# A change to a kernel

A Trainium2 kernel in raw Bass. Each change is traced through the code before it is run; then its result is given, and at the end why.

## The inputs

From the reference program:

~~~python
kernel_name = 'mk_gnn_resnorm_d2_gnn_r32_6052f0'
~~~

The reference program's inputs, by name, type and shape:

~~~text
x: float32 [3125, 128]
src: int32 [103125]
dst: int32 [103125]
edge_attr_20: float32 [103125, 20]
edge_weight: float32 [103125]
L0_gnn_W_in: float32 [128, 128]
L0_gnn_b_in: float32 [128]
L0_gnn_Wf1: float32 [20, 128]
L0_gnn_bf1: float32 [128]
L0_gnn_Wf2: float32 [128, 128]
L0_gnn_bf2: float32 [128]
L0_gnn_Wo1: float32 [128, 128]
L0_gnn_bo1: float32 [128]
L0_gnn_Wo2: float32 [128, 128]
L0_gnn_bo2: float32 [128]
L1_gnn_W1_w: float32 [128, 128]
L1_gnn_W1_b: float32 [128]
L1_gnn_W2_w: float32 [128, 128]
L1_gnn_W2_b: float32 [128]
L1_gnn_Watt_w: float32 [128, 128]
L1_gnn_Watt_b: float32 [128]
L1_gnn_a: float32 [256, 1]
~~~

## The kernel

This version passes the check below. Parts that the changes do not touch are left out, as marked.

~~~python
import math
from contextlib import ExitStack
import concourse.bass as bass
from concourse import mybir
F32 = mybir.dt.float32
BF16 = mybir.dt.bfloat16
I32 = mybir.dt.int32
I16 = mybir.dt.int16
U8 = mybir.dt.uint8
ALU = mybir.AluOpType
ACT = mybir.ActivationFunctionType
AX = mybir.AxisListType.X
P = 128
N, D = 3125, 128
NB = -(-N // P)
NP = NB * P
CB = 5
NC = NB // CB
CN = CB * P
Q = 126
QN = NB * Q
CQ = CB * Q
E, RBF = 103125, 20
WG = 1024
# ... lines 25 to 30 stand in the diff
PAD_DST = 4095
MR = D + 2
W = 6
KT = 3
NK = QN // W
NPAIR = NK * KT
NKT = Q // W
TP = NKT * KT
GB = 3
GP = GB * KT
KW = NB * W
OR = 2
YARD = 17536
SC = 7
TGR = NKT // GB
MAXP = -(-SC * P // KT) - 1
CS_HIGH, CS_LOW, CS_RUN, CS_UNDER, CS_BELOW, CS_PASSES = 9, 10, 11, 13, 14, 19
ROUND = 12582912.0
HG = 5
HB = NB // HG
WN = 42
NWIN = -(-NP // WN)
RW = D + 1
GS = (0, 21, 42, 60, 70, 80, 87, 94, NG)
NS = len(GS) - 1
KS = (8, 8, 7, 4, 4, 3, 3, 3)
LOOPS = [(max(0, (GS[s] * WG * N // E - 16) // P), min(NB, (GS[s + 1] * WG * N // E + 16) // P + 1)) for s in range(NS)]
LOOPS[NS - 1] = (NB - CB, NB)
KF = [[KS[s] + (LOOPS[s][0] <= w < LOOPS[s][1]) for w in range(NB)] for s in range(NS)]
KM = max(KS) + 1
SEG = [g * TG for g in GS]
TS = [SEG[s + 1] - SEG[s] for s in range(NS)]
TB = -(-NT // P)
RB = (0, 32, *range(P, NT, P), NT)
NRB = len(RB) - 1
OBS = [-(-NB // (512 // (RB[b + 1] - RB[b]))) for b in range(NRB)]
R2 = 32 + NB
RMAX = 24
NH = NG * 2
XR = 4
BR = 8
QT, QT_LATE = 7, 9
LATE = 2 * NG - 14
LAG, LEAD = 8, 5
LAG_END, LEAD_END = 6, 3
LN2 = 0.6931471805599453
EPS = 1e-5
SLOPE = 0.2
# ... lines 79 to 84 left out
def build(nc, a, out):
    ctx = ExitStack()
    with ctx:
# ... lines 88 to 95 left out
        table = [dram(f"edge_rows{s}", [(TS[s] + KS[s] + 1) * P, RW]) for s in range(NS)]
        h_table = dram("h_table", [NP, 3 * D], BF16)
        h_rows = h_table.rearrange("n (k d) -> (n k) d", d=D)
        dst16 = dram("dst16", [EP], I16)
        cf_parts = dram("cf_parts", [3, TQ * D], BF16)
        c_tab = dram("c_tab", [NB, P, NB, Q])
        m_tab = dram("m_tab", [NB, P, NB, Q], U8)
        passed = sem("passed")
        def stand_alone(eng):
            eng.sem_inc(passed, 1)
        ps_v = ctx.enter_context(nc.psum_tensor("ps_v", [P, 2, 512], F32))
        ps_wh = ctx.enter_context(nc.psum_tensor("ps_wh", [P, 2, 2, 512], F32))
        ps_d = ctx.enter_context(nc.psum_tensor("ps_d", [P, 2, 512], F32))
        ps_all = [ps_wh[:, k // 2, k % 2, :] for k in range(4)] + [ps_d[:, 0, :], ps_d[:, 1, :], ps_v[:, 0, :]]
        ps_v_flat = ps_v[:, :, :].rearrange("p a n -> p (a n)")
        ps_d_flat = ps_d[:, :, :].rearrange("p a n -> p (a n)")
        ident = sb("ident", [P, P])
        iota_i = sb("iota_i", [P, P], I32)
        iota_f = sb("iota_f", [P, P])
        pcol_i = sb("pcol_i", [P, 1], I32)
        pcol = sb("pcol", [P, 1])
        third = sb("third", [P, 1])
        pmod = sb("pmod", [P, 1])
        ones = sb("ones", [P, P])
        ones_row = sb("ones_row", [1, 512])
        ones3 = sb("ones3", [P, P], BF16)
        neg_ln2 = sb("neg_ln2", [P, 1])
        w_in = sb("w_in", [P, D])
        wf1 = sb("wf1", [P, D])
        wf2 = sb("wf2", [P, D])
        wo1 = sb("wo1", [P, D])
        wo2 = sb("wo2", [P, D])
        w1x = sb("w1x", [P, MR])
        w2 = sb("w2", [P, D])
        watt_t = sb("watt_t", [P, D])
        att2 = sb("att2", [P, 2])
        att_sum = sb("att_sum", [P, 1])
        batt = sb("batt", [P, 1])
        bo1 = sb("bo1", [P, 1])
        bf2 = sb("bf2", [1, D])
        bo2 = sb("bo2", [1, D])
        b1x = sb("b1x", [1, MR])
        b2 = sb("b2", [P, 1])
        c2row = sb("c2row", [1, D])
        cf_row = sb("cf_row", [1, D])
        cf_left = sb("cf_left", [1, D])
        cf_split = sb("cf_split", [1, 3, TQ, D], BF16)
        cf3 = sb("cf3", [P, TQ * D], BF16)
        wa2b = sb("wa2b", [P, P])
        agg_t = sb("agg_t", [P, NP])
# ... lines 146 to 154 stand in the diff
        LATE_AT = [w * LK + max(0, w - (NB - CB)) for w in range(NB + 1)]
        LATE_K = [KF[NS - 1][w] for w in range(NB)]
        CHUNK_K = [LATE_K[c * CB] for c in range(NC)]
        assert LATE_AT[NB] == LATE_TILES and all(LATE_K[w] == CHUNK_K[w // CB] for w in range(NB))
        late = yard[:, 0:LATE_TILES * RW].rearrange("p (t d) -> p t d", d=RW)
        late_in = sems("late_in", NC)
        def last_base(eng, w):
            return value(eng, last_bases[0:1, w:w + 1], TS[NS - 1] * P)
        def load_late(eng, base, w):
            return eng.dma_start(late[:, LATE_AT[w]:LATE_AT[w] + LATE_K[w], :],
                                 table[NS - 1][bass.ds(base, LATE_K[w] * P), :].rearrange("(k p) d -> p k d", p=P)
                                 ).then_inc(late_in[w // CB], 16)
        edges = ctx.enter_context(ExitStack())
        def held(name, shape, dt=F32):
            return edges.enter_context(nc.sbuf_tensor(name, shape, dt))
        win_i = held("win_i", [P, NWIN], I32)
        win_off = held("win_off", [P, NWIN])
        src_col = held("src_col", [P, NT], I32)
        lo_f = held("lo_f", [P, NT])
        pos = held("pos", [P, NT], I32)
        bases = held("bases", [1, NS * NB], I32)
        bases_f = held("bases_f", [1, NS * NB])
        tot_row = held("tot_row", [1, NS * NB])
        tot_all = held("tot_all", [P, NS * NB])
        rounds = held("rounds", [1, 1], I32)
        passes = held("passes", [1, 1], I32)
        slot = held("slot", [P, NS, KM])
        away = held("away", [P, NS, NB, KM])
        w_col = held("w_col", [P, NT])
        dst_lo = held("dst_lo", [NG, 1])
        dst_hi = held("dst_hi", [NG, 1])
        lo_row = held("lo_row", [1, NG])
        span = held("span", [1, NG])
        span_max = held("span_max", [1, 1])
        reached = held("reached", [1, NWIN])
        extra = held("extra", [1, 1])
        top = held("top", [1, 1])
        base_row = held("base_row", [1, NG])
        ctrl = held("ctrl", [1, NG + 2], I32)
        base_b = held("base_b", [P, NG])
        base_p = held("base_p", [P, NG])
        def window(first, w):
            start = nc.s_assert_within((first + w * WN) * 3, 0, (NP - WN) * 3, skip_runtime_bounds_check_because=(
                "base_row is at most NP - WN * (number of windows)"))
            return bass.ds(start, 3 * WN)
        def off_slots():
            for s in range(NS):
                k = KS[s] + 1
                ins = nc.vector.tensor_tensor(away[:, s, :, 0:k], slot[:, s, 0:k].unsqueeze(1).to_broadcast([P, NB, k]),
# ... lines 204 to 206 left out
        def need(eng, s, count):
            if not isinstance(count, int) or count > 0:
                eng.wait_ge(s, count)
        def value(eng, ap, hi, lo=0):
            return eng.value_load(ap, min_val=lo, max_val=hi)
# ... lines 212 to 231 left out
        plot, after = plots(0)
        win1 = plot([P, NB, NT], BF16, 2)
        tri_bf = plot([P, P], BF16, 2)
        sel_w = plot([R2, NB, P], BF16, 2)
        first_2 = plot([R2, NT], BF16, 2)
        early, _ = plots(after[0])
        lo_in = early([NG, WG], I32)
        hi_in = early([NG, WG], I32)
        own = plot([P, NB, P])
        lo_i = plot([P, NT], I32)
# ... lines 242 to 249 left out
        plot, after = plots(0)
# ... lines 251 to 259 left out
        plot, after = plots(shared)
# ... lines 261 to 292 left out
        plot, after = plots(shared)
# ... lines 294 to 313 left out
        def tiles_of(b):
            return b * P, min(P, NT - b * P)
# ... lines 316 to 320 left out
        def own_product(b, k, bank):
            t0, n = span_of(b)
            w0, nw = own_windows(b, k)
            nc.tensor.matmul(bank[:, 0:nw * n], tri_bf[:], win1[:, w0:w0 + nw, t0:t0 + n], start=True, stop=False,
                             skip_group_check=True)
            for w in range(w0, w0 + nw):
                mm = nc.tensor.matmul(bank[:, (w - w0) * n:(w - w0 + 1) * n], sel_w[:, w, :], first_2[:, t0:t0 + n],
                                      start=False, stop=True, skip_group_check=True)
            return mm
        def own_picked(b, k, bank):
            t0, n = span_of(b)
            w0, nw = own_windows(b, k)
            return nc.vector.tensor_tensor(own[:, w0:w0 + nw, 0:n], bank[:, 0:nw * n].rearrange("p (w t) -> p w t", t=n),
                                           win1[:, w0:w0 + nw, t0:t0 + n], ALU.mult)
        def own_place(b):
            t0, n = span_of(b)
            return nc.vector.tensor_reduce(pos_f[:, 0:n], own[:, :, 0:n].rearrange("p w t -> p t w"), AX, ALU.add)
        def place(b):
            t0, n = span_of(b)
            return nc.vector.tensor_copy(pos[:, t0:t0 + n], pos_f[:, 0:n])
        with ExitStack() as prep:
# ... lines 342 to 348 left out
            zero = tmp("zero", [P, KM * RW])
            flat_dst = tmp("flat_dst", [P, NT], I32)
            flat_dst16 = tmp("flat_dst16", [P, NT], I16)
            hi_i = tmp("hi_i", [P, NT], I32)
            hi_bf = tmp("hi_bf", [P, NT], BF16)
            ones_col = tmp("ones_col", [P, 1], BF16)
            before_w = tmp("before_w", [NB, 2, 32])
            tile_n = tmp("tile_n", [P, TB, R2])
            tile_nt = tmp("tile_nt", [R2, NT])
            run_n = tmp("run_n", [R2, NT])
            seg_base = tmp("seg_base", [R2, NS])
            first_n = tmp("first_n", [R2, NT])
            first_i = lo_i[0:R2, :]
            part_i = hi_i[0:R2, :]
            RK_PREP = 13
            consts_in = sem("consts_in")
            src_in = sem("src_in")
            flat_moved = sem("flat_moved")
            x_in = sem("x_in")
            range_in = sem("range_in")
            range_fill = sem("range_fill")
            wrote = sem("wrote")
            cf_back = sem("cf_back")
            pool_made = sem("pool_made")
            zero_made = sem("zero_made")
            agg_zero = sem("agg_zero")
            w1x_zero = sem("w1x_zero")
            flat_cast = sem("flat_cast")
            h_mm = sem("h_mm")
            h_here = sem("h_here")
            h_hi = sem("h_hi")
            h_rest = sem("h_rest")
            h_mid = sem("h_mid")
            h_lo = sem("h_lo")
            small = sem("small")
            small_mm = sem("small_mm")
            cf_ready = sem("cf_ready")
            made = sem("r_made")
            rk = sem("rk")
            rank_mm = sem("rank_mm")
            def h3(c):
                return h3_end if c == NC - 1 else h3_most[:, c * CB:(c + 1) * CB, :]
            def h_bank(c):
                return (ps_v_flat, ps_wh[:, 1, :, :].rearrange("p a n -> p (a n)"))[c % 2][:, 0:CN]
            block = prep.enter_context(nc.Block())
            row = lambda ap: ap.rearrange("(a n) -> a n", a=1)
            col = lambda ap: ap.rearrange("(n a) -> n a", a=1)
            dst_rows = a["dst_row"].rearrange("(g n) -> g n", g=NG)
            tail = E - (NG - 1) * WG
            @block.sync
            def _(sp):
                sp.dma_start(x_t[:], a["x_t"]).then_inc(x_in, 16)
                sp.dma_start(w_in[:], a["L0_gnn_W_in"]).then_inc(x_in, 16)
                sp.dma_start(b_in_b[:], a["L0_gnn_b_in"].partition_broadcast(P)).then_inc(x_in, 16)
                sp.wait_ge(range_fill, 2)
                for t in (lo_in, hi_in):
                    sp.dma_start(t[0:NG - 1, :], dst_rows[0:NG - 1, :]).then_inc(range_in, 16)
                    sp.dma_start(t[NG - 1:NG, 0:tail], dst_rows[NG - 1:NG, 0:tail]).then_inc(range_in, 16)
# ... lines 407 to 414 stand in the diff
                sp.wait_ge(flat_cast, 1)
                sp.dma_start(dst16.rearrange("(p t) -> p t", p=P), flat_dst16[:]).then_inc(flat_moved, 16)
                sp.wait_ge(flat_moved, 32)
                for i in range(2):
                    sp.dma_start(dst_bc[0:3 * WN, i, :],
                                 dst16[i * WG:(i + 1) * WG].partition_broadcast(3 * WN)).then_inc(dst_in[i], 16)
                def store_h(c):
                    sp.wait_ge(h_lo, c + 1)
                    sp.dma_start(h_table[c * CN:(c + 1) * CN, :].rearrange("(b p) f -> p b f", p=P),
                                 h3(c)).then_inc(h_end_out if c == NC - 1 else wrote, 16)
                for c in range(NC - 2):
                    store_h(c)
                sp.wait_ge(cf_ready, 3)
                sp.dma_start(cf_parts, cf_split[:, :, :, :].rearrange("a k c d -> a k (c d)")).then_inc(cf_back, 16)
                store_h(NC - 2)
                sp.wait_ge(cf_back, 16)
                sp.wait_ge(w1x_zero, 4)
                sp.dma_start(cf3[0:3, :], cf_parts).then_inc(cf_back, 16)
                store_h(NC - 1)
                sp.wait_ge(small, 14)
                sp.wait_ge(wrote, 16 * (NS + NC - 1))
                sp.wait_ge(cf_back, 32)
            CONST_LOADS = [
                (wf2[:], a["L0_gnn_Wf2"]), (bf2[:], row(a["L0_gnn_bf2"])),
                (wo1[:], a["L0_gnn_Wo1"]), (bo1[:], col(a["L0_gnn_bo1"])),
                (wo2[:], a["L0_gnn_Wo2"]), (bo2[:], row(a["L0_gnn_bo2"])),
                (watt_t[:], a["watt_t"]), (batt[:], col(a["L1_gnn_Watt_b"])), (att2[:], a["att2"]),
                (w2[:], a["L1_gnn_W2_w"]), (b2[:], col(a["L1_gnn_W2_b"])),
            ]
            n_consts = len(CONST_LOADS) + 5
            @block.scalar
            def _(act):
                act.dma_start(src_col[:], a["src_col"]).then_inc(src_in, 16)
                for dst, src in CONST_LOADS:
                    act.dma_start(dst, src).then_inc(consts_in, 16)
                act.dma_start(w_col[:], a["w_col"]).then_inc(consts_in, 16)
                act.wait_ge(w1x_zero, 3)
                act.dma_start(wf1[0:RBF, :], a["L0_gnn_Wf1"]).then_inc(consts_in, 16)
                act.dma_start(wf1[RBF:RBF + 1, :], row(a["L0_gnn_bf1"])).then_inc(consts_in, 16)
                act.dma_start(w1x[:, 0:D], a["L1_gnn_W1_w"]).then_inc(consts_in, 16)
                act.dma_start(b1x[:, 0:D], row(a["L1_gnn_W1_b"])).then_inc(consts_in, 16)
                def split_cf(k):
                    act.wait_ge(small, 14 + k)
                    left = (cf_row, cf_left, cf_left)[k]
                    nc.scalar.activation(cf_split[:, k, :, :], left[:].unsqueeze(1).to_broadcast([1, TQ, D]),
                                         ACT.Copy).then_inc(cf_ready, 1)
                def high_h(c):
                    act.wait_ge(h_here, c + 1)
# ... lines 463 to 483 left out
            def _(pool):
                nc.gpsimd.memset(zero[:], 0.0).then_inc(zero_made, 1)
# ... lines 486 to 515 left out
            def _(pe):
# ... lines 517 to 529 left out
                for b in range(TB):
                    t0, n = tiles_of(b)
                    for w in range(NB):
                        mm = nc.tensor.matmul(ps_d[0:n, 0, b * 64 + w:b * 64 + w + 1], win1[:, w, t0:t0 + n], ones_col[:],
# ... lines 534 to 538 left out
                nc.tensor.matmul(r[0:1, 0:NG], dst_lo[:], ident[0:NG, 0:NG], start=True, stop=True)
                nc.tensor.matmul(r[0:1, P:P + NG], dst_hi[:], ident[0:NG, 0:NG], start=True,
                                 stop=True).then_inc(small_mm, 1)
                pe.wait_ge(rk, 4)
                for b in range(TB):
                    t0, n = tiles_of(b)
                    mm = nc.tensor.matmul(ps_d_flat[0:R2, t0:t0 + n], tile_n[0:n, b, :], ident[0:n, 0:n], start=True,
# ... lines 546 to 564 left out
                nc.tensor.matmul(r[:, 256:256 + NG], ones_row[:, 0:P], base_row[:], start=True,
# ... lines 566 to 589 left out
            def _(dve):
# ... lines 591 to 604 left out
                        dve.wait_ge(h_rest, c - 1)
                    nc.vector.tensor_tensor(h_sum[:, c % 2, :, :], h_bank(c).rearrange("p (b d) -> p b d", d=D),
                                            b_in_b[:].unsqueeze(1).to_broadcast([P, CB, D]), ALU.add).then_inc(h_here, 1)
                def rest_h(c):
                    dve.wait_ge(h_here, c + 1)
                    dve.wait_ge(h_hi, c + 1)
                    if c >= 2:
                        dve.wait_ge(h_mid, c - 1)
                        dve.wait_ge(h_lo, c - 1)
                    nc.vector.tensor_tensor(h_left[:, c % 2, :, :], h_sum[:, c % 2, :, :],
                                            h3(c)[:, :, 0:D], ALU.subtract).then_inc(h_rest, 1)
                def last_h(c):
                    dve.wait_ge(h_mid, c + 1)
                    dve.wait_ge(h_rest, c + 1)
                    nc.vector.tensor_tensor(h3(c)[:, :, 2 * D:3 * D], h_left[:, c % 2, :, :],
                                            h3(c)[:, :, D:2 * D], ALU.subtract).then_inc(h_lo, 1)
                nc.vector.memset(lo_in[:], N - 1).then_inc(range_fill, 1)
                nc.vector.memset(hi_in[:], 0).then_inc(range_fill, 1)
                nc.vector.memset(w1x[:], 0.0).then_inc(w1x_zero, 1)
                nc.vector.memset(b1x[:], 0.0).then_inc(w1x_zero, 1)
                nc.vector.memset(wf1[:], 0.0).then_inc(w1x_zero, 1)
                nc.vector.memset(cf3[:], 0.0).then_inc(w1x_zero, 1)
                nc.vector.memset(ones[:], 1.0)
                nc.vector.memset(ones3[:], 1.0)
                nc.vector.memset(ones_row[:], 1.0)
                link(nc.vector.memset(neg_ln2[:], -LN2))
                dve.wait_ge(pool_made, 5)
                nc.vector.tensor_copy(iota_f[:], iota_i[:])
                nc.vector.tensor_copy(win_off[:], win_i[:])
                link(nc.vector.tensor_copy(pcol[:], pcol_i[:]))
                nc.vector.tensor_scalar(third[:], pcol[:], 1.0 / 3, -1.0 / 3, ALU.mult, ALU.add)
                dve.wait_ge(src_in, 16)
                rank_link(nc.vector.tensor_scalar(hi_i[:], src_col[:], 7, None, ALU.logical_shift_right))
                rank_link(nc.vector.tensor_copy(hi_bf[:], hi_i[:]))
                for w in range(NB):
                    ins = nc.vector.tensor_scalar(win1[:, w, :], hi_bf[:], float(w), None, ALU.is_equal)
                rank_link(ins)
                dve.wait_ge(x_in, 48)
                rows_h(0)
                dve.wait_ge(range_in, 64)
                link(nc.vector.tensor_reduce(dst_lo[:], lo_in[:], AX, ALU.min))
                link(nc.vector.tensor_reduce(dst_hi[:], hi_in[:], AX, ALU.max))
                rows_h(1)
                dve.wait_ge(flat_moved, 16)
                nc.vector.tensor_copy(flat_dst16[:], flat_dst[:]).then_inc(flat_cast, 1)
                dve.wait_ge(consts_in, 16 * n_consts)
                link(nc.vector.tensor_tensor(att_sum[:], att2[:, 0:1], att2[:, 1:2], ALU.add))
                assert done[0] == 5
                rest_h(0)
# ... lines 654 to 660 stand in the diff
                rank_link(ins)
                assert ranked[0] == 4
                rest_h(1)
                last_h(0)
                last_h(1)
                dve.wait_ge(small_mm, 1)
                r = ps_wh[:, 0, 1, :]
                link(nc.vector.tensor_copy(lo_row[:], r[0:1, 0:NG]))
                link(nc.vector.tensor_tensor(span[:], r[0:1, P:P + NG], lo_row[:], ALU.subtract))
                link(nc.vector.tensor_reduce(span_max[:], span[:], AX, ALU.max))
                link(nc.vector.tensor_scalar(reached[:, 1:NWIN], win_off[0:1, 1:NWIN], span_max[:, 0:1], None, ALU.is_le))
                link(nc.vector.tensor_reduce(extra[:], reached[:, 1:NWIN], AX, ALU.add))
                link(nc.vector.tensor_scalar(top[:], extra[:], -float(WN), float(NP - WN), ALU.mult, ALU.add))
                nc.vector.tensor_scalar(ctrl[:, NG:NG + 1], extra[:], 1.0, None, ALU.add)
                nc.vector.tensor_copy(ctrl[:, NG + 1:NG + 2], extra[:])
                link(nc.vector.tensor_scalar(base_row[:], lo_row[:], top[:, 0:1], None, ALU.min))
                link(nc.vector.tensor_copy(ctrl[:, 0:NG], base_row[:]))
                assert done[0] == 13
                dve.wait_ge(rank_mm, 2)
                nc.vector.tensor_copy(tile_nt[:, 0:512], ps_d[0:R2, 0, :])
                rank_link(nc.vector.tensor_copy(tile_nt[:, 512:NT], ps_d[0:R2, 1, 0:NT - 512]))
                for s in range(NS):
                    t = slice(SEG[s], SEG[s + 1])
                    ins = nc.vector.tensor_tensor_scan(run_n[:, t], tile_nt[:, t], tile_nt[:, t], 0.0, ALU.add, ALU.max)
                rank_link(ins)
                assert ranked[0] == 6
                dve.wait_ge(small_mm, 2)
                s = ps_wh[:, 0, 0, :]
                link(nc.vector.tensor_copy(cf_row[:], s[0:1, 0:D]))
                assert done[0] == 14
                nc.vector.tensor_copy(w1x[:, MR - 1:MR], s[:, 256:257])
                nc.vector.tensor_copy(b1x[:, D:D + 1], ones_row[:, 0:1])
                nc.vector.tensor_copy(b1x[:, MR - 1:MR], s[0:1, 260:261])
                nc.vector.tensor_scalar(wa2b[:], ones[:], s[:, 257:258], None, ALU.mult)
                nc.vector.tensor_copy(c2row[:], s[0:1, D:2 * D])
                rows_h(2)
                rest_h(2)
                dve.wait_ge(cf_ready, 1)
                link(nc.vector.tensor_tensor(cf_left[:], cf_row[:], cf_split[:, 0, 0, :], ALU.subtract))
                dve.wait_ge(rank_mm, 3)
                rank_link(nc.vector.tensor_copy(seg_base[:], ps_d[0:R2, 0, 0:NS]))
                assert ranked[0] == 7
                for s in range(NS):
                    t = slice(SEG[s], SEG[s + 1])
                    ins = nc.vector.scalar_tensor_tensor(first_n[:, t], run_n[:, t], seg_base[:, s:s + 1], tile_nt[:, t],
                                                         ALU.add, ALU.subtract)
                rank_link(ins)
                rank_link(nc.vector.tensor_copy(first_i[:], first_n[:]))
# ... lines 709 to 730 left out
                link(nc.vector.tensor_copy(base_b[:], ps_wh[:, 0, 1, 256:256 + NG]))
# ... lines 732 to 741 left out
        with ExitStack() as conv:
# ... lines 743 to 748 left out
            h_edge = tmp("h_edge", [P, 2, TQ, D])
            x_rows = tmp("x_rows", [P, XR, TQ, RW])
            conv_end = tmp("conv_end", [1, 1])
            pos_now = tmp("pos_now", [P, XR, TQ], I32)
            back = tmp("back", [P, BR, KM, RW])
# ... lines 754 to 764 left out
            lo_put = sem("lo_put")
            x_done = sem("x_done")
# ... lines 767 to 773 left out
            g_put = sem("g_put")
            g_room = sem("g_room")
# ... lines 776 to 807 left out
            while n < len(WINDOWS):
                size = QT_LATE if k >= LATE else QT
                room_left, pieces = size, []
                while room_left and n < len(WINDOWS):
                    s, w = WINDOWS[n]
                    if k < min(2 * GS[s + 1] + (LAG_END if s == NS - 2 else LAG), NH):
# ... lines 814 to 841 left out
            C_LAST = NH - 12
            MID = NH // 2
            BANKS = [(0, 7), (7, 14), (14, 21), (21, 25)]
# ... lines 845 to 862 left out
            def pair_products(b, done):
                t0, t1 = BANKS[b]
                o = slice(t0 * TP, t1 * TP)
                n = (t1 - t0) * TP
# ... lines 867 to 879 left out
            def keys(b):
                t0, t1 = BANKS[b]
                n = t1 - t0
                return nc.vector.tensor_tensor(
                    key2[:, t0 * TP:t1 * TP, :].rearrange("p (b k) u -> p b k u", k=KT),
                    ps_d[:, 0, 0:n * TP].rearrange("p (b k) -> p b k", k=KT).unsqueeze(3).to_broadcast(
                        [P, n * NKT, KT, 2]),
                    blk_key[:, t0 * NKT:t1 * NKT].unsqueeze(2).unsqueeze(3).to_broadcast([P, n * NKT, KT, 2]),
                    ALU.subtract)
            def los(b):
                t0, t1 = BANKS[b]
                n = (t1 - t0) * TP
                return nc.scalar.activation(lo2[:, t0 * TP:t1 * TP, :],
# ... lines 893 to 914 left out
            def base_of(eng, s, w):
                at = w + s * NB
                return value(eng, bases[0:1, bass.ds(at, 1)], TS[s] * P)
            def sources(s, base, k):
                return table[s][bass.ds(base, k * P), :].rearrange("(k p) d -> p k d", p=P)
            block = steps.enter_context(nc.Block())
            @block.sync
            def _(sp):
# ... lines 923 to 926 left out
                n_win = value(sp, ctrl[0:1, NG:NG + 1], NWIN, 1)
# ... lines 928 to 930 left out
                def load_back(n):
                    s, w = WINDOWS[n]
                    if w == 0:
                        all_added(sp, 2 * GS[s + 1])
# ... lines 935 to 948 left out
                def one_window(groups):
                    loaded, stored = at["loaded"], at["stored"]
                    for i in groups:
# ... lines 952 to 957 left out
                        if i + 2 < NG:
# ... lines 959 to 972 left out
                def more_windows():
# ... lines 974 to 980 left out
                    with sp.Fori(0, NG) as i:
                        sp.wait_ge(x_done, i + 1)
# ... lines 983 to 987 left out
                        with sp.Fori(0, n_win) as w:
                            sp.wait_ge(win_used, i * n_win + w + 1)
                            sp.dma_start(h_win[:, 0, :], h_rows[window(first, w), :]).then_inc(g_win, 16)
                def whole_round(n, segments=NS):
                    for s in range(segments):
                        with sp.Fori(0, NB) as w:
                            base = base_of(sp, s, w)
                            sp.dma_start(back[:, 0, 0:KS[s], :], sources(s, base, KS[s])).then_inc(m_in, 16)
                            sp.wait_ge(m_out, n + w + (s * NB + 1))
                            stand_alone(sp)
                def more_rounds(count, first):
                    with sp.Fori(0, count) as r:
# ... lines 1000 to 1004 left out
                with sp.If(n_win > 1):
                    more_windows()
                    sp.wait_ge(g_room, NG + 1)
# ... lines 1008 to 1013 left out
                with sp.If(n_win < 2):
                    sp.wait_ge(rk, RK_ALL)
                    n_round = value(sp, rounds[0:1, 0:1], RMAX + 1, 1)
                    one_window(range(MID // 2, NG))
                    rest_of_window()
                    with sp.If(n_round > 1):
                        sp.wait_ge(back_out, len(SETS))
                        all_added(sp, NH)
# ... lines 1022 to 1024 left out
                with sp.If(n_pass > 1):
                    with sp.Fori(1, n_pass) as k:
                        sp.wait_ge(l_key, k * len(BANKS))
                        stand_alone(sp)
                        with sp.Fori(0, NB) as t:
# ... lines 1030 to 1042 left out
                all_added(sp, NH)
# ... lines 1044 to 1046 left out
            def _(pe):
                n_win = value(pe, ctrl[0:1, NG:NG + 1], NWIN, 1)
# ... lines 1049 to 1052 left out
                def gather(j, bank, rows, first_window):
                    for q in range(TQ):
# ... lines 1055 to 1058 left out
                def second(j):
                    for q in range(TQ):
# ... lines 1061 to 1068 left out
                def rows_part(k):
                    i, j = k // 2, k % 2
                    if k >= 2:
                        pe.wait_ge(x_done, k - 1)
# ... lines 1073 to 1141 left out
                def one_window(halves):
                    for k in halves:
                        if k < NH:
# ... lines 1145 to 1148 left out
                        if k + 2 < NH:
# ... lines 1150 to 1160 left out
                def more_windows():
# ... lines 1162 to 1164 left out
                    pe.sem_inc(win_used, 1)
                    with pe.Fori(0, NG) as i:
                        pe.wait_ge(g_in, i * 32 + 32)
                        pe.wait_ge(x_done, i + 1)
# ... lines 1169 to 1176 left out
                        with pe.Fori(1, n_win) as w:
# ... lines 1178 to 1184 left out
                def whole_round(n, segments=NS):
                    for s in range(segments):
                        with pe.Fori(0, NB) as w:
                            pe.wait_ge(m_one, n + w + (s * NB + 1))
                            for k in range(KS[s]):
                                mm = nc.tensor.matmul(acc(0), back[:, 0, k, 0:D], wide_one[:, k, :], start=k == 0,
                                                      stop=k == KS[s] - 1)
                            mm.then_inc(m_mm, 1)
                def more_rounds(count, first):
                    with pe.Fori(0, count) as r:
# ... lines 1195 to 1212 left out
                pe.wait_ge(h_copied, NH)
                with pe.If(n_pass > 1):
                    with pe.Fori(1, n_pass) as k:
# ... lines 1216 to 1224 left out
                        with pe.Fori(0, NB) as t:
# ... lines 1226 to 1229 left out
            def _(act):
                n_win = value(act, ctrl[0:1, NG:NG + 1], NWIN, 1)
# ... lines 1232 to 1239 left out
                def weighted_h(j, bank, t):
                    for q in range(TQ):
# ... lines 1242 to 1267 left out
                def put_lo(r, at):
                    return nc.scalar.activation(x_rows[:, r, :, D:RW], lo_f[:, at].rearrange("p (q a) -> p q a", a=1),
                                                ACT.Copy)
                def one_window(halves):
                    for k in halves:
                        if k == 0:
                            softplus(1, 0)
                        if k % 2 == 0 and k + 4 < NH:
                            load_f(k // 2 + 2)
                        if k < NH:
                            act.wait_ge(win_used, k + 1)
                            if k % 2 and k + 4 < NH:
                                load_dst(k // 2 + 2)
                            if k >= 2:
                                act.wait_ge(x_done, k - 1)
                            weighted_h(k % 2, 0, lambda q: slice(k * TQ + q, k * TQ + q + 1)).then_inc(h_copied, 1)
                            if k >= XR:
                                act.wait_ge(added[k % XR], k // XR * TQ * 16)
                            if k == 0:
                                act.wait_ge(lo_made, 2)
                            put_lo(k % XR, slice(k * TQ, (k + 1) * TQ)).then_inc(lo_put, 1)
# ... lines 1289 to 1292 left out
                        if k + 2 < NH:
# ... lines 1294 to 1300 left out
                def more_windows():
                    act.wait_ge(lo_made, 2)
                    count_all()
                    with act.Fori(0, NG) as i:
# ... lines 1305 to 1307 left out
                        act.wait_ge(g_room, i + 1)
                        stand_alone(act)
                        for j in range(2):
                            weighted_h(j, j, lambda q: bass.ds(i * TG + j * TQ + q, 1)).then_inc(h_copied, 1)
                            put_lo(j, bass.ds(i * TG + j * TQ, TQ)).then_inc(lo_put, 1)
# ... lines 1313 to 1320 left out
                with act.If(n_pass > 1):
                    with act.Fori(1, n_pass) as k:
# ... lines 1323 to 1326 left out
            def _(dve):
                n_win = value(dve, ctrl[0:1, NG:NG + 1], NWIN, 1)
# ... lines 1329 to 1335 left out
                def product(j, r):
                    return nc.vector.tensor_tensor(x_rows[:, r, :, 0:D],
                                                   ps_wh[:, j, 0, :].rearrange("p (q d) -> p q d", d=D),
                                                   h_edge[:, j, :, :], ALU.mult)
                def places(r, at):
                    return nc.vector.tensor_copy(pos_now[:, r, :], pos[:, at])
# ... lines 1342 to 1352 left out
                def products(k):
                    if k >= XR:
                        dve.wait_ge(added[k % XR], k // XR * TQ * 16)
                    dve.wait_ge(h_copied, k + 1)
                    dve.wait_ge(wh_done, k + 1)
                    product(k % 2, k % XR).then_inc(x_done, 1)
# ... lines 1359 to 1506 left out
                def rest_of_tables():
# ... lines 1508 to 1514 left out
                    nc.vector.tensor_copy(last_away[:, :, :], away[:, NS - 1, :, 0:KS[NS - 1] + 1])
                    for s in range(NS):
                        ins = nc.vector.tensor_scalar(share[:, s * NB:(s + 1) * NB], tot_row[:, s * NB:(s + 1) * NB],
                                                      1.0 / (KS[s] * P), None, ALU.mult)
                    table_link(ins)
                    for s in range(NS):
                        w0, w1 = LOOPS[s]
                        ins = nc.vector.tensor_scalar(share[:, s * NB + w0:s * NB + w1], share[:, s * NB + w0:s * NB + w1],
                                                      -1.0 / KS[s], None, ALU.add)
# ... lines 1524 to 1534 left out
                def one_window(halves):
                    for k in halves:
# ... lines 1537 to 1542 left out
                        if k + 1 < NH:
# ... lines 1544 to 1548 left out
                        if k < NH:
# ... lines 1550 to 1566 left out
                def more_windows():
# ... lines 1568 to 1573 left out
                    dve.sem_inc(x_done, 1)
                    with dve.Fori(0, NG) as i:
# ... lines 1576 to 1581 left out
                        with dve.Fori(0, n_win) as w:
# ... lines 1583 to 1585 left out
                        dve.wait_ge(g_room, i + 1)
                        dve.wait_ge(h_copied, i * 2 + 2)
                        stand_alone(dve)
                        for j in range(2):
                            places(j, bass.ds(i * TG + j * TQ, TQ))
                            ins = product(j, j)
                        ins.then_inc(x_done, 1)
                def whole_round(n, segments=NS):
                    for s in range(segments):
                        with dve.Fori(0, NB) as w:
                            dve.wait_ge(m_in, (n + w + s * NB) * 16 + 16)
                            off_window(back_lo[:, 0, 0:KS[s]],
                                       away[:, s, bass.ds(w, 1), 0:KS[s]].rearrange("p a k -> p (a k)"),
                                       back[:, 0, 0:KS[s], D]).then_inc(m_off, 1)
                            dve.wait_ge(m_off, n + w + (s * NB + 1))
                            compare(wide_one[:, 0:KS[s], :], back_lo[:, 0, 0:KS[s]], KS[s],
# ... lines 1602 to 1605 left out
                def past(s, cols, k):
                    nc.vector.tensor_scalar(tot_all[:, cols], tot_all[:, cols], -float(k * P), None, ALU.add)
                    return nc.vector.tensor_scalar(bases_f[:, cols], bases_f[:, cols], float(k * P), float(TS[s] * P),
                                                   ALU.add, ALU.min)
                def more_rounds(count, first):
                    with dve.Fori(0, count) as r:
                        for s in range(NS):
                            ins = past(s, slice(s * NB, (s + 1) * NB), KS[s])
# ... lines 1614 to 1647 left out
                with dve.If(n_pass > 1):
                    with dve.Fori(1, n_pass) as k:
                        dve.wait_ge(l_out, k * (NB * 32) - NB * 32)
                        nc.vector.tensor_scalar(tile_of[:, :, :], tile_of[:, :, :], float(KT), None,
                                                ALU.add).then_inc(l_pick, 1)
                        dve.wait_ge(l_pick, k * 2 - 1)
                        picks().then_inc(l_pick, 1)
                        for b in range(len(BANKS)):
                            dve.wait_ge(l_pair, k * len(BANKS) + (b + 1 - len(BANKS)))
                            keys(b).then_inc(l_key, 1)
                        dve.wait_ge(l_key, k * len(BANKS))
                        dve.wait_ge(l_lo, k * len(BANKS))
                        stand_alone(dve)
                        with dve.Fori(0, NB) as t:
                            at = k * NB + t
                            dve.wait_ge(l_in, at * 16 + (1 - NB) * 16)
                            for g in range(TGR):
                                n = at * TGR + (g + 1 - NB * TGR)
                                one_hots(0, t * TP + g * GP, iota_lo, iota_key).then_inc(l_oh, 1)
                                dve.wait_ge(l_mm, n)
                                nc.vector.tensor_tensor(cells(0, g * GB * W), counted(count_bank),
                                                        cells(0, g * GB * W), ALU.add).then_inc(l_add, 1)
                            dve.wait_ge(l_add, n)
                            nc.vector.tensor_scalar(linked_now[:, 0, :, :], stage[:, 0, :, :], 1.0, 0.0, ALU.min,
                                                    ALU.max).then_inc(l_mask, 1)
                nc.vector.memset(conv_end[:], 0.0).then_inc(ended, 1)
            @block.gpsimd
            def _(pool):
                n_win = value(pool, ctrl[0:1, NG:NG + 1], NWIN, 1)
                def scatter(s, places_here, rows):
                    return pool.indirect_dma_start(table[s], bass.IndirectOffsetOnAxis(places_here, 0), rows, None)
                def range_tables():
                    pool.wait_ge(pos_put, NRB)
                    pool.wait_ge(h_end_out, 16)
                    nc.gpsimd.memset(anti, 0.0).then_inc(r7_made, 1)
                    pool.wait_ge(r7_made, 1)
                    nc.gpsimd.affine_select(out=anti, in_=anti, compare_op=ALU.not_equal, fill=1.0, base=1 - P,
                                            pattern=[[1, P]], channel_multiplier=1).then_inc(r7_made, 1)
                    nc.gpsimd.memset(ones_bf, 1.0).then_inc(r7_made, 1)
                    nc.gpsimd.iota(blk_i, [[1, NK]], base=0, channel_multiplier=0).then_inc(r7_made, 1)
                    nc.gpsimd.iota(tid_i, [[P, SC]], base=0, channel_multiplier=1).then_inc(r7_made, 1)
                    nc.gpsimd.iota(three_i, [[KT, MAXP]], base=KT, channel_multiplier=0).then_inc(r7_made, 1)
                    nc.gpsimd.iota(key_i, [[1, KW]], base=0, channel_multiplier=0).then_inc(r7_made, 1)
                def one_window():
                    for s in range(NS):
                        for k in range(2 * GS[s], 2 * GS[s + 1]):
                            if k == R_FROM:
                                range_tables()
                            if k * TQ in RB:
# ... lines 1697 to 1710 stand in the diff
                            for j in range(2):
                                for q in range(TQ):
# ... lines 1713 to 1720 stand in the diff
                    one_window()
        edges.close()
        room = sb("room", [P, 2, NP])
        x1 = room[:, 0, :].rearrange("p (b d) -> p b d", d=D)
        x1_t = room[:, 1, :]
        loan = sb("loan", [P, QN + NB * MR])
        s2_b = loan[:, 0:QN]
        msg_sb = loan[:, QN:QN + NB * MR].rearrange("p (b m) -> p b m", m=MR)
        gates = sb("gates", [P, QN])
        s1_gate = sb("s1_gate", [P, NB])
        s1_part = sb("s1_part", [P, NB])
        ln_eps = sb("ln_eps", [P, 1])
        ln_log = sb("ln_log", [P, NB])
        ln_var = sb("ln_var", [P, NB])
        ln_rstd = sb("ln_rstd", [P, NB])
        ln_back = sb("ln_back", [P, NB])
        def stats(dve, src, st, mv, c, stats_done, before):
            n = 2 * (before + c)
            need(dve, stats_done, n)
            for b in range(CB):
                ins = nc.vector.bn_stats(st[:, b, :], src[0:Q, c * CB + b, :])
            ins.then_inc(stats_done, 1)
            dve.wait_ge(stats_done, n + 1)
            for b in range(CB):
                ins = nc.vector.bn_aggr(mv[:, c * CB + b, :], st[:, b, :])
            ins.then_inc(stats_done, 1)
        def inverse_deviation(act, mv, c, stats_done, rough, before):
            r = slice(c * CB, (c + 1) * CB)
            n = 2 * (before + c)
            act.wait_ge(stats_done, n + 2)
            nc.scalar.activation(ln_log[0:Q, r], mv[:, r, 1], ACT.Ln, bias=ln_eps[0:Q, 0:1]).then_inc(rough, 1)
            act.wait_ge(rough, n + 1)
            nc.scalar.activation(ln_rstd[0:Q, r], ln_log[0:Q, r], ACT.Exp, scale=-0.5).then_inc(rough, 1)
        def refined(pool, mv, c, stats_done, rough, refine, rstd_done, before):
            r = slice(c * CB, (c + 1) * CB)
            n = (before + c) * 6
            here = ln_rstd[0:Q, r]
            pool.wait_ge(stats_done, 2 * (before + c) + 2)
            nc.gpsimd.tensor_tensor(ln_var[0:Q, r], mv[:, r, 1], ln_eps[0:Q, 0:1].to_broadcast([Q, CB]),
                                    ALU.add).then_inc(refine, 1)
            nc.gpsimd.tensor_scalar(ln_back[0:Q, r], mv[:, r, 0], -1.0, None, ALU.mult).then_inc(refine, 1)
            pool.wait_ge(rough, 2 * (before + c) + 2)
            pool.wait_ge(refine, n + 2)
            nc.gpsimd.tensor_tensor(ln_var[0:Q, r], ln_var[0:Q, r], here, ALU.mult).then_inc(refine, 1)
            pool.wait_ge(refine, n + 3)
            nc.gpsimd.tensor_tensor(ln_var[0:Q, r], ln_var[0:Q, r], here, ALU.mult).then_inc(refine, 1)
            pool.wait_ge(refine, n + 4)
            nc.gpsimd.tensor_scalar(ln_var[0:Q, r], ln_var[0:Q, r], -0.5, 1.5, ALU.mult, ALU.add).then_inc(refine, 1)
# ... lines 1769 to 1774 left out
        with ExitStack() as nodes:
# ... lines 1776 to 1813 left out
            assert LATE_TILES * RW <= after[0]
# ... lines 1815 to 1898 left out
            def _(sp):
# ... lines 1900 to 1907 left out
                def load_counts(n):
# ... lines 1909 to 1911 left out
                    else:
                        last = (n + 1) * CB * HG * Q
                        sp.wait_ge(late_sum, next((w // CB + 1 for w in range(NB) if LATE_AT[w + 1] * RW >= last), NC))
# ... lines 1915 to 1920 left out
                sp.dma_start(x1[0:Q, :, :], a["x_rows"][0:QN, :].rearrange("(b p) d -> p b d", p=Q)).then_inc(x_in, 16)
# ... lines 1922 to 1940 left out
            def _(pool):
                pool.wait_ge(ended, 1)
                all_added(pool, NH)
# ... lines 1944 to 2099 left out
            def _(act):
# ... lines 2101 to 2146 left out
                all_added(act, NH)
# ... lines 2148 to 2406 left out
def kernel(**inputs):
# ... lines 2408 to 2411 left out
    pad = EP - E
    spad = SC * P * P - E
# ... lines 2414 to 2416 left out
    cols = lambda v: v.reshape(NT, P).T
    tiles = lambda v: v.reshape(SC, P, P).transpose(1, 0, 2)
    arrays = {
        "x_rows": x, "x_t": x.T,
# ... lines 2421 to 2438 left out
~~~

## The check

Each version is built for the chip and then run in the instruction-level simulator with its race detector on. The run must end, and the outputs must be finite and agree with the reference within bounds. A version can fail by a data race, a semaphore race, a deadlock, NaN or inf, wrong values, a read of memory that it has not written, or a refusal by the build. The simulator fills memory that was never written with NaN and refuses most reads of bytes that still belong to an earlier tile.

## Change 1, to the kernel above

~~~diff
--- before.py
+++ after.py
@@ -25,6 +25,7 @@
 NG = -(-E // WG)
 EP = NG * WG
 NT = EP // P
+REAL = -(-E // P)
 HALF = 512
 TQ = HALF // P
 TG = WG // P
@@ -146,9 +147,11 @@
         last_bases = sb("last_bases", [1, NB], I32)
         last_away = sb("last_away", [P, NB, KS[NS - 1] + 1])
         added = sems("added", XR)
+        def scattered(r, halves):
+            return 16 * sum(min(TQ, REAL - k * TQ) for k in range(r, halves, XR))
         def all_added(eng, halves):
             for r in range(XR):
-                eng.wait_ge(added[r], (halves + XR - 1 - r) // XR * TQ * 16)
+                eng.wait_ge(added[r], scattered(r, halves))
         yard = sb("yard", [P, YARD])
         LK = KS[NS - 1]
         LATE_TILES = NB * LK + CB
@@ -407,8 +410,9 @@
                 sp.dma_start(flat_dst[:], a["dst_row"].rearrange("(p t) -> p t", p=P)).then_inc(flat_moved, 16)
                 sp.wait_ge(zero_made, 1)
                 for s in range(NS):
-                    sp.dma_start(table[s][TS[s] * P:(TS[s] + KS[s] + 1) * P, :].rearrange("(p r) d -> p (r d)", p=P),
-                                 zero[:, 0:(KS[s] + 1) * RW]).then_inc(wrote, 16)
+                    t0, t1 = TS[s] - (NT - REAL if s == NS - 1 else 0), TS[s] + KS[s] + 1
+                    sp.dma_start(table[s][t0 * P:t1 * P, :].rearrange("(p r) d -> p (r d)", p=P),
+                                 zero[:, 0:(t1 - t0) * RW]).then_inc(wrote, 16)
                 sp.wait_ge(f_ones, 1)
                 for i in range(2):
                     sp.dma_start(f_t[0:RBF, i, :], a["f_t"][:, i * WG:(i + 1) * WG]).then_inc(f_in[i], 16)
@@ -654,7 +658,7 @@
                 dve.wait_ge(made, 10)
                 dve.wait_ge(rank_mm, 1)
                 counts_in = ps_d[:, 0, 0:TB * 64].rearrange("p (b w) -> p b w", w=64)
-                t0, n = tiles_of(TB - 1)
+                n = REAL - tiles_of(TB - 1)[0]
                 for k in (0, 32):
                     nc.vector.tensor_copy(tile_n[:, 0:TB - 1, k:k + NB], counts_in[:, 0:TB - 1, 0:NB])
                     ins = nc.vector.tensor_copy(tile_n[0:n, TB - 1, k:k + NB], counts_in[0:n, TB - 1, 0:NB])
@@ -1697,14 +1701,14 @@
                                 pool.wait_ge(pos_put, RB.index(k * TQ) + 1)
                             pool.wait_ge(lo_put, k + 1)
                             pool.wait_ge(x_done, k + 1)
-                            for q in range(TQ):
+                            for q in range(min(TQ, REAL - k * TQ)):
                                 scatter(s, pos[:, k * TQ + q:k * TQ + q + 1],
                                         x_rows[:, k % XR, q, :]).then_inc(added[k % XR], 16)
                 def more_windows():
                     range_tables()
                     pool.sem_inc(g_room, 1)
                     for s in range(NS):
-                        with pool.Fori(GS[s], GS[s + 1]) as i:
+                        with pool.Fori(GS[s], min(GS[s + 1], NG - 1)) as i:
                             pool.wait_ge(lo_put, i * 2 + 2)
                             pool.wait_ge(x_done, i + 2)
                             stand_alone(pool)
@@ -1713,8 +1717,15 @@
                                     scatter(s, pos_now[:, j, q:q + 1], x_rows[:, j, q, :]).then_inc(g_put, 16)
                             pool.wait_ge(g_put, i * (2 * TQ * 16) + 2 * TQ * 16)
                             pool.sem_inc(g_room, 1)
+                    pool.wait_ge(lo_put, NH)
+                    pool.wait_ge(x_done, NG + 1)
+                    for t in range((NG - 1) * TG, REAL):
+                        j, q = divmod(t - (NG - 1) * TG, TQ)
+                        scatter(NS - 1, pos_now[:, j, q:q + 1], x_rows[:, j, q, :]).then_inc(g_put, 16)
+                    pool.wait_ge(g_put, REAL * 16)
+                    pool.sem_inc(g_room, 1)
                     for r in range(XR):
-                        pool.sem_inc(added[r], (NH + XR - 1 - r) // XR * TQ * 16)
+                        pool.sem_inc(added[r], scattered(r, NH))
                 with pool.If(n_win > 1):
                     more_windows()
                 with pool.If(n_win < 2):
~~~

### Trace

1. The diff, hunk by hunk.
 - Hunk 1 adds `REAL = -(-E // P)`.
 - Hunk 2 adds `scattered(r, halves)` and uses it for the `added[r]` thresholds in `all_added`.
 - Hunk 3 starts the zero store of the last table at tile `TS[s] - (NT - REAL)`. It touches `zero`, `table[7]` and `wrote`.
 - Hunk 4 sets `n` to `REAL - tiles_of(TB - 1)[0]` for the copies into `tile_n[0:n, TB - 1, ...]` and no longer assigns `t0`.
 - Hunk 5 shortens the `q` loop of the scatter in `one_window`.
 - Hunk 6 stops the last Fori of `more_windows` at `NG - 1`.
 - Hunk 7 adds a straight tail after that Fori, on `lo_put`, `x_done`, `g_put` and `g_room`, and changes the closing increments of `added`.

2. Constants. E = 103125 and WG = 1024 give NG = 101, EP = 103424, NT = 808 and REAL = 806. TQ = 4, TG = 8 and NH = 202. GS ends 94, 101, so SEG[7] = 752 and TS[7] = 56. NT - REAL = 2. Tile 805 starts at edge 103040 and holds 85 real edges and 43 pads; tiles 806 and 807 are all padding.

3. Do the `added` thresholds match the increments?
 - `one_window` now runs `range(min(TQ, REAL - k * TQ))`. For k = 0 this is min(4, 806) = 4, for k = 100 it is 4, for k = 200 it is min(4, 6) = 4, and for k = 201 it is min(4, 2) = 2.
 - Slot 1 receives k = 1, 5, ..., 201, which is 50 full halves and 2 tiles: 202 * 16 = 3232.
 - `scattered(1, 202)` is 16 * (50 * 4 + 2) = 3232. Slot 0 has 51 halves and 3264; slots 2 and 3 have 50 and 3200 each.
 - For `all_added(sp, 2 * GS[s + 1])` with 188, each slot has 47 halves and 3008, the old number.
 No threshold exceeds what arrives.

4. Do waits that keep the old formula still hold? `products(k)` and the activation both wait `added[k % XR]` for `k // XR * TQ * 16`. At k = 201 this is 50 * 64 = 3200 on slot 1, the sum of the full halves 1 to 197. Half 201's own scatters wait for `x_done` and `lo_put` of half 201, so they cannot help to meet it. The short half is the last in its slot, so no later formula counts it as full.

5. Does the zero store fit? For s = 7, t0 = 56 - 2 = 54 and t1 = 56 + 3 + 1 = 60, so 6 tiles, and `zero[:, 0:6 * RW]`. KM = 9, so `zero` has 9 * RW columns. For s = 0 the width is 9 * RW, exactly its extent. The table slice is 768 rows, split as 128 by 6, and its end equals the table's size. The names t0 and t1 are local to that loop. `wrote` still gets one 16 per segment, as `16 * (NS + NC - 1)` expects.

6. Can a table row be left unwritten, or zeroed and also scattered?
 - The last segment now scatters tiles 752 to 805, which is 54 tiles or 6912 rows. The zero store begins at row 54 * 128 = 6912.
 - The positions are packed ones: window counts per tile, prefixed along the tiles by `tensor_tensor_scan`, then a segment base over windows. If tiles 806 and 807 count zero, the packed positions cover rows 0 to 6911 once each and the zeros cover 6912 to 7679.
 - In the passing kernel all 56 * 128 rows must be filled, so each pad has a counted place. The 43 pads of tile 805 are still scattered and counted.
 The remaining condition is that the last two tiles count zero.

7. Do they? tiles_of(6) is (768, 40), so n = 806 - 768 = 38. The copies write rows 0 to 37 of `tile_n[:, 6, k:k + NB]`.
 - The PE reads `tile_n[0:n, b, :]` with its own `t0, n = tiles_of(b)`, so 40 rows and all R2 = 57 columns. Rows 38 and 39 must therefore hold zeros from elsewhere.
 - The copies fill columns 0 to 24 and 32 to 56 only. Columns 25 to 31 are read by the same transpose, so something outside the copies initialises `tile_n`, and the DVE waits `made >= 10` first.
 - That initialising write, in all likelihood a memset in the Pool block, is left out. Whether it spans the whole tile or only the gap columns is not visible. A whole-tile zero fill before the `made` wait gives rows 38 and 39 the value 0 and orders it ahead of the copies. The printed lines show no fault, and this place carries the main doubt.

8. Dropping `t0` on the DVE: the lines after it use `tile_n` with `n`, and `own_product`, `own_picked`, `own_place` and `place` each take their own `t0, n` from `span_of`. The scan loops use `t`. The destination starts at partition 0, and source and destination both have 38 rows.

9. Positions of tiles 806 and 807 are still computed from `own`, and may coincide with others. They reach DRAM only through `scatter`, which now never names them: the last q of k = 201 is 1, so tile 805. Unused `x_rows` rows 2 and 3 of slot 1 go nowhere.

10. Reads by window. `base_of` is bounded by TS[7] * P = 7168, and a load of at most 4 tiles ends at row 7680, the table end. Every row there is scattered or zeroed. A zero row beyond a window's own rows is the same kind that closed each table before, and the `away` places mask it.

11. `more_windows`, taken only for n_win > 1.
 - Pool runs i = 94 to 99 in the last Fori; after i = 99 `g_put` is 100 * 128 = 12800 and `g_room` is 1 + 100 = 101.
 - The DVE at i = 100 waits `g_room` 101, then raises `x_done` to 102. The tail waits `lo_put` 202 and `x_done` NG + 1 = 102, the values the loop would use at i = 100.
 - The tail runs t = 800 to 805, with (j, q) from (0, 0) to (1, 1), so 6 scatters and 96: `g_put` reaches 12896 = 806 * 16. `g_room` becomes 102, the NG + 1 that SP awaits.
 - The closing `sem_inc` values equal `scattered(r, NH)`, which `all_added` wants. The tail has no `stand_alone`, but `one_window` likewise issues scatters straight after its waits, and no printed wait uses `passed`.

12. New operands: every scatter keeps its shapes and issues from GpSimd, which the Trainium skill names for indirect DMA. Unique destination indices within one DMA, which that skill demands, hold because the packed places are distinct. No new allocation is made.

13. Weighing. Semaphore totals, table coverage and bounds all close. The riskiest new access is the transpose's read of rows 38 and 39 of `tile_n[:, 6, :]`; the need to fill columns 25 to 31 shows an initialising write exists before `made >= 10`, though its extent is unprinted. If it covered only the gap, that read of memory that it has not written would be the first failure. The forecast is a pass.

Verdict before the run: it passes the check (chance of passing: 79 in 100).

### Result

The version passed the check. It also gave the right result on a Trainium2 chip.

## Why change 1 passed

A near version produced NaN or inf:

~~~text
NonfiniteError: edge_rows7 has 33024 nan elements, 50%
~~~

From that version to this one:

~~~diff
--- before.py
+++ after.py
@@ -411,6 +411,7 @@
                 sp.wait_ge(zero_made, 1)
                 for s in range(NS):
-                    sp.dma_start(table[s][TS[s] * P:(TS[s] + KS[s] + 1) * P, :].rearrange("(p r) d -> p (r d)", p=P),
-                                 zero[:, 0:(KS[s] + 1) * RW]).then_inc(wrote, 16)
+                    t0, t1 = TS[s] - (NT - REAL if s == NS - 1 else 0), TS[s] + KS[s] + 1
+                    sp.dma_start(table[s][t0 * P:t1 * P, :].rearrange("(p r) d -> p (r d)", p=P),
+                                 zero[:, 0:(t1 - t0) * RW]).then_inc(wrote, 16)
                 sp.wait_ge(f_ones, 1)
                 for i in range(2):
~~~

The easiest break is in rows 6912 to 7167 of `table[7]`. The scatter now stops at tile 805: `range(min(TQ, REAL - k * TQ))` gives 2 at k = 201. The last segment therefore sends 806 - 752 = 54 tiles, which fill rows 0 to 6911 as packed places. The old zero store began at `TS[s] * P` = 56 * 128 = 7168. The two tiles between would have no writer, yet loads such as `load_late` take whole tiles from a window's base and can run over them.

`t0 = TS[s] - (NT - REAL if s == NS - 1 else 0)` starts the zeros at tile 54, and `zero[:, 0:(t1 - t0) * RW]` widens the source to 6 of the tile's 9 blocks. Scatter and zeros meet at row 6912.

The near version lacked only this. Its message counts 33024 NaN, which is 2 * 128 * 129: two tiles of RW = 129. At 50% the read had 66048 elements, four tiles, the size of a four-tile window load; likely that, as the message names no instruction. The rule, from the code and the message: each row a load can reach needs a writer. In the kernel before the change the scatters of all 56 tiles, the two padding tiles included, filled rows 0 to 7167.

The trace in hindsight. Step 6 decided it: it put the zero store's start at row 6912, where the scatter's 54 tiles end, and the near version's NaN count of exactly two tiles bears that out. One step is false. Step 1 lists a "Hunk 7", but the diff has six: the shortened `q` loop and the Fori bound stand in one hunk, and the tail is the sixth. Step 7 rested on a left-out initialising write for rows 38 and 39 of `tile_n`; the finite, correct outputs settle that those rows did no harm. The sums 3232, 3264, 3200, 12800 and 12896 recount correctly. Whether a run entered `more_windows` is not shown, so the tail of step 11 rests on its arithmetic alone.

To carry over. When a change drops padding writes into a table that is loaded in whole tiles, check that the zero fill moves to the new end of the written rows, and that completion counts and tile counts shrink by the same number of tiles.
